# A change to a kernel

A Trainium2 kernel in Tile. Each change is traced through the code before it is run; then its result is given, and at the end why.

## The inputs

From the reference program:

~~~python
kernel_name = 'mk_xattn_seq_d1_seqx_r4_95ed9b'
~~~

The reference program's inputs, by name, type and shape:

~~~text
x: float32 [4, 512, 512]
ctx_2048: float32 [4, 512, 512]
mask_BxS2_bf1: bool [4, 512]
L0_xattn_ln1_w: float32 [512]
L0_xattn_ln1_b: float32 [512]
L0_xattn_q_w: float32 [512, 512]
L0_xattn_q_b: float32 [512]
L0_xattn_k_w: float32 [512, 512]
L0_xattn_k_b: float32 [512]
L0_xattn_v_w: float32 [512, 512]
L0_xattn_v_b: float32 [512]
L0_xattn_cproj_w: float32 [512, 512]
L0_xattn_cproj_b: float32 [512]
L0_xattn_ln2_w: float32 [512]
L0_xattn_ln2_b: float32 [512]
L0_xattn_fc_w: float32 [512, 2048]
L0_xattn_fc_b: float32 [2048]
L0_xattn_proj_w: float32 [2048, 512]
L0_xattn_proj_b: float32 [512]
~~~

## The kernel

This version passes the check below.

~~~python
from contextlib import ExitStack
import numpy as np
import concourse.bass as bass
import concourse.tile as tile
from concourse import mybir
from concourse.bass import ts
from concourse.masks import make_identity
from concourse._compat import with_exitstack
F32 = mybir.dt.float32
U8 = mybir.dt.uint8
AF = mybir.ActivationFunctionType
ALU = mybir.AluOpType
PSUM = bass.MemoryType.PSUM
FMAX = float(np.finfo(np.float32).max)
EPS = 1e-5
P = 128
B, L, D, H = 4, 512, 512, 16
HD = D // H
INNER = 4 * D
NT = L // P
ND = D // P
NG = ND
HG = H // NG
NF = INNER // P
LN1W, LN1B, QB, KB, LN2W, LN2B, FCB = 0, 4, 8, 12, 16, 20, 24
NVEC = 24 + NF
@with_exitstack
def xattn_block(ctx: ExitStack, tc: tile.TileContext, x, enc, mask, q_w, k_w, v_w, c_w, fc_w, p_w, vecs, rows, out):
    nc = tc.nc
    scale = float(np.float32(1.0) / np.sqrt(HD).astype(np.float32))
    const = ctx.enter_context(tc.tile_pool(name="const", bufs=1))
    hpool = ctx.enter_context(tc.tile_pool(name="hidden", bufs=1))
    actp = ctx.enter_context(tc.tile_pool(name="act", bufs=2))
    small = ctx.enter_context(tc.tile_pool(name="small", bufs=4))
    ps_tp = ctx.enter_context(tc.tile_pool(name="ps_tp", bufs=2, space=PSUM))
    ps_acc = ctx.enter_context(tc.tile_pool(name="ps_acc", bufs=3, space=PSUM))
    ident = const.tile([P, P], F32, tag="ident", name="ident")
    make_identity(nc, ident)
    eps = const.tile([P, 1], F32, tag="eps", name="eps")
    nc.vector.memset(eps, EPS)
    vec = const.tile([P, NVEC], F32, tag="vec", name="vec")
    row = const.tile([P, 3, D], F32, tag="row", name="row")
    fcw = const.tile([P, ND, INNER], F32, tag="fcw", name="fcw")
    hid = [hpool.tile([P, NT, D], F32, tag=f"hid{b}", name=f"hid{b}") for b in range(B)]
    turn = [0]
    def evacuate(dst, src):
        turn[0] ^= 1
        if turn[0]:
            nc.vector.tensor_copy(dst, src)
        else:
            nc.scalar.copy(dst, src)
    def ln_stats(b, which):
        mv = small.tile([P, NT, 2], F32, tag="mv", name=f"mv{which}_{b}")
        for t in range(NT):
            st = small.tile([P, 6], F32, tag="st", name=f"st{which}_{b}_{t}")
            nc.vector.bn_stats(st, hid[b][:, t, :])
            nc.vector.bn_aggr(mv[:, t, :], st)
        sd = small.tile([P, NT], F32, tag="sd", name=f"sd{which}_{b}")
        nc.scalar.activation(sd, mv[:, :, 1], AF.Sqrt, bias=eps, scale=1.0)
        rs = small.tile([P, NT], F32, tag="rs", name=f"rs{which}_{b}")
        nc.vector.reciprocal(rs, sd)
        return mv, rs
    def ln_tile(b, t, which, stats, dst):
        mv, rs = stats
        w, bi = (LN1W, LN1B) if which == 1 else (LN2W, LN2B)
        xn = actp.tile([P, D], F32, tag="xn", name=f"xn{which}_{b}_{t}")
        nc.vector.tensor_scalar(xn, hid[b][:, t, :], mv[:, t, 0:1], rs[:, t : t + 1], ALU.subtract, ALU.mult)
        tp = ps_tp.tile([P, ND, P], F32, tag="tp", name=f"tpx{which}_{b}_{t}")
        for d in range(ND):
            nc.tensor.transpose(tp[:, d, :], xn[:, ts(d, P)], ident)
        on_dve = t % 2
        for d in range(ND):
            o = dst[:, d, ts(t, P)]
            wd, bd = vec[:, w + d : w + d + 1], vec[:, bi + d : bi + d + 1]
            if on_dve:
                nc.vector.tensor_scalar(o, tp[:, d, :], wd, bd, ALU.mult, ALU.add)
            else:
                nc.scalar.activation(o, tp[:, d, :], AF.Identity, bias=bd, scale=wd)
        nc.gpsimd.tensor_tensor(hid[b][:, t, :], hid[b][:, t, :], row[:, which, :], ALU.add)
    def act_T(b, which):
        return actp.tile([P, ND, L], F32, tag="actT", name=f"actT{which}_{b}")
    yT = {}
    def ln2_pieces(b):
        state = {}
        def first():
            yT[b] = act_T(b, 2)
            state["st"] = ln_stats(b, 2)
        return [first] + [lambda t=t: ln_tile(b, t, 2, state["st"], yT[b]) for t in range(NT)]
    with ExitStack() as actx:
        wp = actx.enter_context(tc.tile_pool(name="wp", bufs=1))
        kv = actx.enter_context(tc.tile_pool(name="kv", bufs=2))
        raw = actx.enter_context(tc.tile_pool(name="raw", bufs=4))
        one = actx.enter_context(tc.tile_pool(name="one", bufs=1))
        prob = actx.enter_context(tc.tile_pool(name="prob", bufs=8))
        ps_sc = actx.enter_context(tc.tile_pool(name="ps_sc", bufs=3, space=PSUM))
        wq, wk, wv, wc = (wp.tile([P, ND, D], F32, tag=n, name=n) for n in ("wq", "wk", "wv", "wc"))
        m8 = wp.tile([P, B, L], U8, tag="m8", name="m8")
        def load_x(b):
            for t in range(NT):
                nc.sync.dma_start(out=hid[b][:, t, :], in_=x[b, ts(t, P), :])
        encs = {}
        def load_enc(b):
            for t in range(NT):
                e = raw.tile([P, D], F32, tag="enc", name=f"enc_{b}_{t}")
                nc.sync.dma_start(out=e, in_=enc[b, ts(t, P), :])
                encs[b, t] = e
        def load_w(dst, src):
            nc.gpsimd.dma_start(out=dst, in_=src.rearrange("(c p) n -> p c n", p=P))
        load_enc(0)
        nc.sync.dma_start(out=vec, in_=vecs)
        nc.sync.dma_start(out=row, in_=rows[None, :, :].broadcast_to([P, 3, D]))
        load_x(0)
        nc.sync.dma_start(out=m8, in_=mask[None, :, :].broadcast_to([P, B, L]))
        load_w(wv, v_w)
        load_w(wk, k_w)
        load_w(wq, q_w)
        for b in range(1, B):
            load_x(b)
        load_w(wc, c_w)
        load_w(fcw, fc_w)
        S = {}
        def prep_enc(b, t):
            if t == 0:
                S["eT", b] = actp.tile([P, ND, L], F32, tag="actT", name=f"encT_{b}")
                S["V", b] = kv.tile([P, NT, D], F32, tag="V", name=f"V_{b}")
            eT = S["eT", b]
            tp = ps_tp.tile([P, ND, P], F32, tag="tp", name=f"tpe_{b}_{t}")
            for d in range(ND):
                nc.tensor.transpose(tp[:, d, :], encs[b, t][:, ts(d, P)], ident)
            evacuate(eT[:, :, ts(t, P)], tp)
            acc = ps_acc.tile([P, D], F32, tag="acc", name=f"accv_{b}_{t}")
            for d in range(ND):
                nc.tensor.matmul(acc, eT[:, d, ts(t, P)], wv[:, d, :], start=(d == 0), stop=(d == ND - 1))
            nc.vector.tensor_tensor(S["V", b][:, t, :], acc, row[:, 0, :], ALU.add)
        def prep_x(b, t):
            if t == 0:
                S["xT", b] = act_T(b, 1)
                S["st", b] = ln_stats(b, 1)
                mb = kv.tile([P, L], F32, tag="mb", name=f"mb_{b}")
                nc.vector.tensor_scalar(mb, m8[:, b, :], 0.0, FMAX, ALU.is_equal, ALU.mult)
                S["mb", b] = mb
            ln_tile(b, t, 1, S["st", b], S["xT", b])
        def prep_k(b, g):
            kT = kv.tile([P, L], F32, tag="kT", name=f"kT_{b}_{g}")
            acc = ps_acc.tile([P, L], F32, tag="acc", name=f"acck_{b}_{g}")
            for d in range(ND):
                nc.tensor.matmul(acc, wk[:, d, ts(g, P)], S["eT", b][:, d, :], start=(d == 0), stop=(d == ND - 1))
            nc.scalar.activation(kT, acc, AF.Identity, bias=vec[:, KB + g : KB + g + 1], scale=1.0)
            S["kT", b, g] = kT
        def prep_q(b, g):
            qT = kv.tile([P, L], F32, tag="qT", name=f"qT_{b}_{g}")
            acc = ps_acc.tile([P, L], F32, tag="acc", name=f"accq_{b}_{g}")
            for d in range(ND):
                nc.tensor.matmul(acc, wq[:, d, ts(g, P)], S["xT", b][:, d, :], start=(d == 0), stop=(d == ND - 1))
            nc.vector.tensor_scalar(qT, acc, vec[:, QB + g : QB + g + 1], -scale, ALU.add, ALU.mult)
            S["qT", b, g] = qT
        def prep_batch(b):
            return (
                [lambda t=t: prep_enc(b, t) for t in range(NT)]
                + [lambda t=t: prep_x(b, t) for t in range(NT)]
                + [lambda: prep_k(b, 0), lambda: prep_q(b, 0)]
            )
        def softmax(b, g, qt):
            if qt == 0:
                S["sums", b, g] = small.tile([P, NT, HG], F32, tag="sums", name=f"sums_{b}_{g}")
            qT, kT, sums = S["qT", b, g], S["kT", b, g], S["sums", b, g]
            scs = []
            for h in range(HG):
                sc = ps_sc.tile([P, L], F32, tag="sc", name=f"sc_{b}_{g}_{qt}_{h}")
                r = slice(h * HD, (h + 1) * HD)
                nc.tensor.matmul(sc, qT[r, ts(qt, P)], kT[r, :], start=True, stop=True)
                scs.append(sc)
            ps = []
            for h in range(HG):
                s = prob.tile([P, L], F32, tag="s", name=f"s_{b}_{g}_{qt}_{h}")
                mn = small.tile([P, 1], F32, tag="mn", name=f"mn_{b}_{g}_{qt}_{h}")
                nc.vector.tensor_tensor_reduce(
                    out=s, in0=scs[h], in1=S["mb", b], scale=1.0, scalar=FMAX,
                    op0=ALU.add, op1=ALU.min, accum_out=mn,
                )
                nc.scalar.activation(s, s, AF.Exp, bias=mn, scale=-1.0, accum_out=sums[:, qt, h : h + 1])
                ps.append(s)
            return ps
        def attend(b, g, qt, ps):
            if qt == 0:
                S["av", b, g] = ps_acc.tile([P, L], F32, tag="acc", name=f"av_{b}_{g}")
            av, V = S["av", b, g], S["V", b]
            pT = kv.tile([P, HG, NT, P], F32, tag="pT", name=f"pT_{b}_{g}_{qt}")
            for h in range(HG):
                tp = ps_tp.tile([P, NT, P], F32, tag="tp", name=f"tpp_{b}_{g}_{qt}_{h}")
                for c in range(NT):
                    nc.tensor.transpose(tp[:, c, :], ps[h][:, ts(c, P)], ident)
                evacuate(pT[:, h, :, :], tp)
            for c in range(NT):
                for h in range(HG):
                    nc.tensor.matmul(
                        av[h * HD : (h + 1) * HD, ts(qt, P)],
                        V[:, c, g * P + h * HD : g * P + (h + 1) * HD],
                        pT[:, h, c, :],
                        start=(c == 0),
                        stop=(c == NT - 1),
                    )
            if qt == NT - 1:
                normalize(b, g)
        def normalize(b, g):
            if g == 0:
                S["oT", b] = one.tile([P, NG, L], F32, tag="oT", name=f"oT_{b}")
            rs = small.tile([P, NT * HG], F32, tag="rsum", name=f"rsum_{b}_{g}")
            nc.vector.reciprocal(rs, S["sums", b, g].rearrange("p t h -> p (t h)"))
            rr = one.tile([P, NT * HG, HD], F32, tag="rr", name=f"rr_{b}_{g}")
            nc.vector.tensor_copy(rr, rs[:, :, None].broadcast_to([P, NT * HG, HD]))
            rrf = rr.rearrange("p a d -> p (a d)")
            tp = ps_tp.tile([P, NT, P], F32, tag="tp", name=f"tpr_{b}_{g}")
            for t in range(NT):
                nc.tensor.transpose(tp[:, t, :], rrf[:, ts(t, P)], ident)
            rb = one.tile([P, L], F32, tag="rb", name=f"rb_{b}_{g}")
            nc.scalar.copy(rb, tp.rearrange("p t q -> p (t q)"))
            nc.vector.tensor_tensor(S["oT", b][:, g, :], S["av", b, g], rb, ALU.mult)
        def cproj(b, t):
            acc = ps_acc.tile([P, D], F32, tag="acc", name=f"accc_{b}_{t}")
            for g in range(NG):
                nc.tensor.matmul(acc, S["oT", b][:, g, ts(t, P)], wc[:, g, :], start=(g == 0), stop=(g == NG - 1))
            nc.vector.tensor_tensor(hid[b][:, t, :], acc, hid[b][:, t, :], ALU.add)
        for piece in prep_batch(0):
            piece()
        late = []
        pending = None
        for b in range(B):
            for g in range(NG):
                if g == 0 and b + 1 < B:
                    load_enc(b + 1)
                if g + 1 < NG:
                    fill = [lambda b=b, g=g: prep_k(b, g + 1), lambda b=b, g=g: prep_q(b, g + 1)]
                elif b + 1 < B:
                    fill = prep_batch(b + 1)
                else:
                    fill = ln2_pieces(0)
                for qt in range(NT):
                    ps = softmax(b, g, qt)
                    if pending:
                        attend(*pending)
                    pending = (b, g, qt, ps)
                    if qt == 0:
                        fill = late + fill
                        late = []
                    n = -(-len(fill) // (NT - qt))
                    for piece in fill[:n]:
                        piece()
                    fill = fill[n:]
            late = [lambda b=b, t=t: cproj(b, t) for t in range(NT)]
        attend(*pending)
        for piece in late:
            piece()
    mp = ctx.enter_context(tc.tile_pool(name="mlp", bufs=1))
    gp = ctx.enter_context(tc.tile_pool(name="gelu", bufs=2))
    op = ctx.enter_context(tc.tile_pool(name="outs", bufs=3))
    ps_fc = ctx.enter_context(tc.tile_pool(name="ps_fc", bufs=3, space=PSUM))
    pw = mp.tile([P, NF, D], F32, tag="pw", name="pw")
    for i in range(4):
        nc.gpsimd.dma_start(
            out=pw[:, ts(i, NF // 4), :],
            in_=p_w[i * INNER // 4 : (i + 1) * INNER // 4, :].rearrange("(c p) n -> p c n", p=P),
        )
    for b in range(B):
        gT = gp.tile([P, NF, L], F32, tag="gT", name=f"gT_{b}")
        for f in range(NF):
            acc = ps_fc.tile([P, L], F32, tag="fc", name=f"accf_{b}_{f}")
            for d in range(ND):
                nc.tensor.matmul(acc, fcw[:, d, ts(f, P)], yT[b][:, d, :], start=(d == 0), stop=(d == ND - 1))
            nc.scalar.activation(gT[:, f, :], acc, AF.Gelu_apprx_tanh, bias=vec[:, FCB + f : FCB + f + 1], scale=1.0)
        if b + 1 < B:
            for piece in ln2_pieces(b + 1):
                piece()
        for t in range(NT):
            acc = ps_acc.tile([P, D], F32, tag="acc", name=f"accp_{b}_{t}")
            for f in range(NF):
                nc.tensor.matmul(acc, gT[:, f, ts(t, P)], pw[:, f, :], start=(f == 0), stop=(f == NF - 1))
            o = op.tile([P, D], F32, tag="o", name=f"o_{b}_{t}")
            nc.vector.tensor_tensor(o, acc, hid[b][:, t, :], ALU.add)
            nc.sync.dma_start(out=out[b, ts(t, P), :], in_=o)
def kernel(**inputs):
    import concourse.bacc as bacc
    from concourse.bass_utils import run_bass_kernel_spmd
    a = {k.replace("L0_xattn_", ""): np.ascontiguousarray(v) for k, v in inputs.items()}
    def chunks(v):
        return v.reshape(-1, P).T
    arrays = {
        "x": a["x"],
        "enc": a["ctx_2048"],
        "mask": a["mask_BxS2_bf1"].view(np.uint8),
        "q_w": a["q_w"],
        "k_w": a["k_w"],
        "v_w": a["v_w"],
        "c_w": a["cproj_w"],
        "fc_w": a["fc_w"],
        "p_w": a["proj_w"],
        "vecs": np.ascontiguousarray(
            np.concatenate([chunks(a[n]) for n in ("ln1_w", "ln1_b", "q_b", "k_b", "ln2_w", "ln2_b", "fc_b")], axis=1)
        ),
        "rows": np.stack([a["v_b"], a["cproj_b"], a["proj_b"]]),
    }
    arrays = {f"{n}_dram": v for n, v in arrays.items()}
    nc = bacc.Bacc("TRN2", target_bir_lowering=False, num_devices=1)
    args = [
        nc.dram_tensor(n, v.shape, mybir.dt.from_np(v.dtype), kind="ExternalInput").ap() for n, v in arrays.items()
    ]
    args.append(nc.dram_tensor("out_dram", (B, L, D), F32, kind="ExternalOutput").ap())
    with tile.TileContext(nc) as tc:
        xattn_block(tc, *args)
    r = run_bass_kernel_spmd(nc, [arrays], core_ids=[0])
    return r.results[0]["out_dram"]
~~~

## The check

Each version is built for the chip and then run in the instruction-level simulator with its race detector on. The run must end, and the outputs must be finite and agree with the reference within bounds. A version can fail by a data race, a semaphore race, a deadlock, NaN or inf, wrong values, a read of memory that it has not written, or a refusal by the build. The simulator fills memory that was never written with NaN and refuses most reads of bytes that still belong to an earlier tile. Tile gives a tile its slot at its first write; tiles of one tag take their slots in the order in which the code first writes them, while other ready work may be reordered; a deadlock over slots is found when the kernel is built. The race detector takes semaphore waits and drains, with what follows from them, as order. Queue order serves between TensorE's matmuls and transposes, except in the row-tile case below; on another engine it does not order a compute instruction's write after an earlier compute instruction's read, whatever the distance. It also counts as data races, when nothing orders them, two engines on one PSUM bank and 32-partition quadrant, reads included; two matmuls from different row tiles of one tiling mode into one bank and quadrant; and two Pool instructions in which different Q7 cores both read or both write the same 16 partitions, the cores being counted from each operand's start partition. A wait on an engine's compute instruction covers its earlier compute instructions. Most reads of SBUF or PSUM bytes last written under another tensor's name are refused, padding included.

## Change 1, to the kernel above

~~~diff
--- before.py
+++ after.py
@@ -22,277 +22,344 @@
 NG = ND
 HG = H // NG
 NF = INNER // P
+NQ = 4
+FQ = NF // NQ
+NI = P // HD
+NJ = L // HD
 LN1W, LN1B, QB, KB, LN2W, LN2B, FCB = 0, 4, 8, 12, 16, 20, 24
 NVEC = 24 + NF
 @with_exitstack
-def xattn_block(ctx: ExitStack, tc: tile.TileContext, x, enc, mask, q_w, k_w, v_w, c_w, fc_w, p_w, vecs, rows, out):
+def xattn_block(ctx: ExitStack, tc: tile.TileContext, x, encT, mask, q_w, k_w, v_w, c_w, fc_w, p_w, vecs, rows, out):
     nc = tc.nc
     scale = float(np.float32(1.0) / np.sqrt(HD).astype(np.float32))
     const = ctx.enter_context(tc.tile_pool(name="const", bufs=1))
-    hpool = ctx.enter_context(tc.tile_pool(name="hidden", bufs=1))
-    actp = ctx.enter_context(tc.tile_pool(name="act", bufs=2))
+    one = ctx.enter_context(tc.tile_pool(name="one", bufs=1))
+    two = ctx.enter_context(tc.tile_pool(name="two", bufs=2))
+    tiles = ctx.enter_context(tc.tile_pool(name="tiles", bufs=4))
+    hidp = ctx.enter_context(tc.tile_pool(name="hidp", bufs=6))
     small = ctx.enter_context(tc.tile_pool(name="small", bufs=4))
-    ps_tp = ctx.enter_context(tc.tile_pool(name="ps_tp", bufs=2, space=PSUM))
-    ps_acc = ctx.enter_context(tc.tile_pool(name="ps_acc", bufs=3, space=PSUM))
+    ps_big = ctx.enter_context(tc.tile_pool(name="ps_big", bufs=1, space=PSUM))
+    ps_acc = ctx.enter_context(tc.tile_pool(name="ps_acc", bufs=4, space=PSUM))
+    ctx.enter_context(tc.manual_schedule())
     ident = const.tile([P, P], F32, tag="ident", name="ident")
-    make_identity(nc, ident)
-    eps = const.tile([P, 1], F32, tag="eps", name="eps")
-    nc.vector.memset(eps, EPS)
     vec = const.tile([P, NVEC], F32, tag="vec", name="vec")
     row = const.tile([P, 3, D], F32, tag="row", name="row")
-    fcw = const.tile([P, ND, INNER], F32, tag="fcw", name="fcw")
-    hid = [hpool.tile([P, NT, D], F32, tag=f"hid{b}", name=f"hid{b}") for b in range(B)]
-    turn = [0]
-    def evacuate(dst, src):
-        turn[0] ^= 1
-        if turn[0]:
-            nc.vector.tensor_copy(dst, src)
+    m8 = const.tile([P, B, L], U8, tag="m8", name="m8")
+    nhalf = const.tile([P, NT], F32, tag="nhalf", name="nhalf")
+    wq, wk, wv, wc = (const.tile([P, ND, D], F32, tag=n, name=n) for n in ("wq", "wk", "wv", "wc"))
+    S = {}
+    def acc_tile(name):
+        return ps_acc.tile([P, D], F32, tag="acc", name=name)
+    def ln_stat(key, t, src):
+        if t == 0:
+            S["mv", key] = small.tile([P, NT, 2], F32, tag="mv", name=f"mv{key[0]}_{key[1]}")
+        st = small.tile([P, 6], F32, tag="st", name=f"st{key[0]}_{key[1]}_{t}")
+        nc.vector.bn_stats(st, src)
+        nc.vector.bn_aggr(S["mv", key][:, t, :], st)
+    def ln_rs(key):
+        ve = small.tile([P, NT], F32, tag="ve", name=f"ve{key[0]}_{key[1]}")
+        nc.gpsimd.tensor_scalar(ve, S["mv", key][:, :, 1], EPS, 1.0, ALU.add, ALU.mult)
+        rs = small.tile([P, NT], F32, tag="rs", name=f"rs{key[0]}_{key[1]}")
+        nc.gpsimd.tensor_tensor(rs, ve, nhalf, ALU.pow)
+        S["rs", key] = rs
+    def ln_norm(key, t, dst, src):
+        nc.vector.tensor_scalar(
+            dst, src, S["mv", key][:, t, 0:1], S["rs", key][:, t : t + 1], ALU.subtract, ALU.mult
+        )
+    def ln_turn(key, d, xn, dst):
+        w, bi = (LN1W, LN1B) if key[0] == 1 else (LN2W, LN2B)
+        tp = acc_tile(f"tp{key[0]}_{key[1]}_{d}")
+        for t in range(NT):
+            nc.tensor.transpose(tp[:, ts(t, P)], xn[t][:, ts(d, P)], ident)
+        wd, bd = vec[:, w + d : w + d + 1], vec[:, bi + d : bi + d + 1]
+        if d % 2:
+            nc.vector.tensor_scalar(dst[:, d, :], tp, wd, bd, ALU.mult, ALU.add)
         else:
-            nc.scalar.copy(dst, src)
-    def ln_stats(b, which):
-        mv = small.tile([P, NT, 2], F32, tag="mv", name=f"mv{which}_{b}")
-        for t in range(NT):
-            st = small.tile([P, 6], F32, tag="st", name=f"st{which}_{b}_{t}")
-            nc.vector.bn_stats(st, hid[b][:, t, :])
-            nc.vector.bn_aggr(mv[:, t, :], st)
-        sd = small.tile([P, NT], F32, tag="sd", name=f"sd{which}_{b}")
-        nc.scalar.activation(sd, mv[:, :, 1], AF.Sqrt, bias=eps, scale=1.0)
-        rs = small.tile([P, NT], F32, tag="rs", name=f"rs{which}_{b}")
-        nc.vector.reciprocal(rs, sd)
-        return mv, rs
-    def ln_tile(b, t, which, stats, dst):
-        mv, rs = stats
-        w, bi = (LN1W, LN1B) if which == 1 else (LN2W, LN2B)
-        xn = actp.tile([P, D], F32, tag="xn", name=f"xn{which}_{b}_{t}")
-        nc.vector.tensor_scalar(xn, hid[b][:, t, :], mv[:, t, 0:1], rs[:, t : t + 1], ALU.subtract, ALU.mult)
-        tp = ps_tp.tile([P, ND, P], F32, tag="tp", name=f"tpx{which}_{b}_{t}")
+            nc.scalar.activation(dst[:, d, :], tp, AF.Identity, bias=bd, scale=wd)
+    def load_enc(b):
+        S["eT", b] = one.tile([P, ND, L], F32, tag="encT", name=f"encT_{b}")
         for d in range(ND):
-            nc.tensor.transpose(tp[:, d, :], xn[:, ts(d, P)], ident)
-        on_dve = t % 2
+            nc.sync.dma_start(out=S["eT", b][:, d, :], in_=encT[b, ts(d, P), :])
+    def load_x(b):
+        S["xn", b] = [tiles.tile([P, D], F32, tag="xn", name=f"xn1_{b}_{t}") for t in range(NT)]
+        for t in range(NT):
+            nc.sync.dma_start(out=S["xn", b][t], in_=x[b, ts(t, P), :])
+    def ln1(b):
+        xn = S["xn", b]
+        for t in range(NT):
+            ln_stat((1, b), t, xn[t])
+        ln_rs((1, b))
+        for t in range(NT):
+            ln_norm((1, b), t, xn[t], xn[t])
+    def ln1_turn(b, d):
+        if d == 0:
+            S["xT", b] = one.tile([P, ND, L], F32, tag="xT", name=f"xT_{b}")
+        ln_turn((1, b), d, S["xn", b], S["xT", b])
+    def make_mb(b):
+        mb = two.tile([P, L], F32, tag="mb", name=f"mb_{b}")
+        nc.vector.tensor_scalar(mb, m8[:, b, :], 0.0, FMAX, ALU.is_equal, ALU.mult)
+        S["mb", b] = mb
+    def prep_k(b, g):
+        kT = two.tile([P, L], F32, tag="kT", name=f"kT_{b}_{g}")
+        acc = acc_tile(f"acck_{b}_{g}")
         for d in range(ND):
-            o = dst[:, d, ts(t, P)]
-            wd, bd = vec[:, w + d : w + d + 1], vec[:, bi + d : bi + d + 1]
-            if on_dve:
-                nc.vector.tensor_scalar(o, tp[:, d, :], wd, bd, ALU.mult, ALU.add)
-            else:
-                nc.scalar.activation(o, tp[:, d, :], AF.Identity, bias=bd, scale=wd)
-        nc.gpsimd.tensor_tensor(hid[b][:, t, :], hid[b][:, t, :], row[:, which, :], ALU.add)
-    def act_T(b, which):
-        return actp.tile([P, ND, L], F32, tag="actT", name=f"actT{which}_{b}")
-    yT = {}
-    def ln2_pieces(b):
-        state = {}
-        def first():
-            yT[b] = act_T(b, 2)
-            state["st"] = ln_stats(b, 2)
-        return [first] + [lambda t=t: ln_tile(b, t, 2, state["st"], yT[b]) for t in range(NT)]
-    with ExitStack() as actx:
-        wp = actx.enter_context(tc.tile_pool(name="wp", bufs=1))
-        kv = actx.enter_context(tc.tile_pool(name="kv", bufs=2))
-        raw = actx.enter_context(tc.tile_pool(name="raw", bufs=4))
-        one = actx.enter_context(tc.tile_pool(name="one", bufs=1))
-        prob = actx.enter_context(tc.tile_pool(name="prob", bufs=8))
-        ps_sc = actx.enter_context(tc.tile_pool(name="ps_sc", bufs=3, space=PSUM))
-        wq, wk, wv, wc = (wp.tile([P, ND, D], F32, tag=n, name=n) for n in ("wq", "wk", "wv", "wc"))
-        m8 = wp.tile([P, B, L], U8, tag="m8", name="m8")
-        def load_x(b):
+            nc.tensor.matmul(acc, wk[:, d, ts(g, P)], S["eT", b][:, d, :], start=(d == 0), stop=(d == ND - 1))
+        nc.scalar.activation(kT, acc, AF.Identity, bias=vec[:, KB + g : KB + g + 1], scale=1.0)
+        S["kT", b, g] = kT
+    def prep_q(b, g):
+        qT = two.tile([P, L], F32, tag="qT", name=f"qT_{b}_{g}")
+        acc = acc_tile(f"accq_{b}_{g}")
+        for d in range(ND):
+            nc.tensor.matmul(acc, wq[:, d, ts(g, P)], S["xT", b][:, d, :], start=(d == 0), stop=(d == ND - 1))
+        nc.vector.tensor_scalar(qT, acc, vec[:, QB + g : QB + g + 1], -scale, ALU.add, ALU.mult)
+        S["qT", b, g] = qT
+    def prep_v(b, g):
+        vst = two.tile([P, NT, P], F32, tag="vst", name=f"vst_{b}_{g}")
+        acc = acc_tile(f"accv_{b}_{g}")
+        for t in range(NT):
+            for d in range(ND):
+                nc.tensor.matmul(
+                    acc[:, ts(t, P)], S["eT", b][:, d, ts(t, P)], wv[:, d, ts(g, P)],
+                    start=(d == 0), stop=(d == ND - 1),
+                )
+        bias = row[:, 0, ts(g, P)]
+        nc.vector.tensor_tensor(
+            vst, acc.rearrange("p (t f) -> p t f", t=NT), bias[:, None, :].broadcast_to([P, NT, P]), ALU.add
+        )
+        vr = two.tile([P, NT, NI, P], F32, tag="vr", name=f"vr_{b}_{g}")
+        for i in range(NI):
             for t in range(NT):
-                nc.sync.dma_start(out=hid[b][:, t, :], in_=x[b, ts(t, P), :])
-        encs = {}
-        def load_enc(b):
-            for t in range(NT):
-                e = raw.tile([P, D], F32, tag="enc", name=f"enc_{b}_{t}")
-                nc.sync.dma_start(out=e, in_=enc[b, ts(t, P), :])
-                encs[b, t] = e
-        def load_w(dst, src):
-            nc.gpsimd.dma_start(out=dst, in_=src.rearrange("(c p) n -> p c n", p=P))
-        load_enc(0)
-        nc.sync.dma_start(out=vec, in_=vecs)
-        nc.sync.dma_start(out=row, in_=rows[None, :, :].broadcast_to([P, 3, D]))
-        load_x(0)
-        nc.sync.dma_start(out=m8, in_=mask[None, :, :].broadcast_to([P, B, L]))
-        load_w(wv, v_w)
-        load_w(wk, k_w)
-        load_w(wq, q_w)
-        for b in range(1, B):
-            load_x(b)
-        load_w(wc, c_w)
-        load_w(fcw, fc_w)
-        S = {}
-        def prep_enc(b, t):
-            if t == 0:
-                S["eT", b] = actp.tile([P, ND, L], F32, tag="actT", name=f"encT_{b}")
-                S["V", b] = kv.tile([P, NT, D], F32, tag="V", name=f"V_{b}")
-            eT = S["eT", b]
-            tp = ps_tp.tile([P, ND, P], F32, tag="tp", name=f"tpe_{b}_{t}")
-            for d in range(ND):
-                nc.tensor.transpose(tp[:, d, :], encs[b, t][:, ts(d, P)], ident)
-            evacuate(eT[:, :, ts(t, P)], tp)
-            acc = ps_acc.tile([P, D], F32, tag="acc", name=f"accv_{b}_{t}")
-            for d in range(ND):
-                nc.tensor.matmul(acc, eT[:, d, ts(t, P)], wv[:, d, :], start=(d == 0), stop=(d == ND - 1))
-            nc.vector.tensor_tensor(S["V", b][:, t, :], acc, row[:, 0, :], ALU.add)
-        def prep_x(b, t):
-            if t == 0:
-                S["xT", b] = act_T(b, 1)
-                S["st", b] = ln_stats(b, 1)
-                mb = kv.tile([P, L], F32, tag="mb", name=f"mb_{b}")
-                nc.vector.tensor_scalar(mb, m8[:, b, :], 0.0, FMAX, ALU.is_equal, ALU.mult)
-                S["mb", b] = mb
-            ln_tile(b, t, 1, S["st", b], S["xT", b])
-        def prep_k(b, g):
-            kT = kv.tile([P, L], F32, tag="kT", name=f"kT_{b}_{g}")
-            acc = ps_acc.tile([P, L], F32, tag="acc", name=f"acck_{b}_{g}")
-            for d in range(ND):
-                nc.tensor.matmul(acc, wk[:, d, ts(g, P)], S["eT", b][:, d, :], start=(d == 0), stop=(d == ND - 1))
-            nc.scalar.activation(kT, acc, AF.Identity, bias=vec[:, KB + g : KB + g + 1], scale=1.0)
-            S["kT", b, g] = kT
-        def prep_q(b, g):
-            qT = kv.tile([P, L], F32, tag="qT", name=f"qT_{b}_{g}")
-            acc = ps_acc.tile([P, L], F32, tag="acc", name=f"accq_{b}_{g}")
-            for d in range(ND):
-                nc.tensor.matmul(acc, wq[:, d, ts(g, P)], S["xT", b][:, d, :], start=(d == 0), stop=(d == ND - 1))
-            nc.vector.tensor_scalar(qT, acc, vec[:, QB + g : QB + g + 1], -scale, ALU.add, ALU.mult)
-            S["qT", b, g] = qT
-        def prep_batch(b):
-            return (
-                [lambda t=t: prep_enc(b, t) for t in range(NT)]
-                + [lambda t=t: prep_x(b, t) for t in range(NT)]
-                + [lambda: prep_k(b, 0), lambda: prep_q(b, 0)]
+                nc.sync.dma_start(
+                    out=vr[ts(i, HD), t, :, :], in_=vst[:, t, :].rearrange("(j k) f -> k j f", k=HD)
+                )
+        S["vr", b, g] = vr.rearrange("p t j f -> p (t j) f")
+    def scores(b, g, qt):
+        if qt == 0:
+            S["sums", b, g] = small.tile([P, NT, HG], F32, tag="sums", name=f"sums_{b}_{g}")
+        qT, kT, sums = S["qT", b, g], S["kT", b, g], S["sums", b, g]
+        sc = ps_big.tile([P, HG, L], F32, tag="big", name=f"sc_{b}_{g}_{qt}")
+        for h in range(HG):
+            r = slice(h * HD, (h + 1) * HD)
+            nc.tensor.matmul(sc[:, h, :], qT[r, ts(qt, P)], kT[r, :], start=True, stop=True)
+        ps = []
+        for h in range(HG):
+            s = tiles.tile([P, L], F32, tag="s", name=f"s_{b}_{g}_{qt}_{h}")
+            mn = small.tile([P, 1], F32, tag="mn", name=f"mn_{b}_{g}_{qt}_{h}")
+            nc.vector.tensor_tensor_reduce(
+                out=s, in0=sc[:, h, :], in1=S["mb", b], scale=1.0, scalar=FMAX,
+                op0=ALU.add, op1=ALU.min, accum_out=mn,
             )
-        def softmax(b, g, qt):
-            if qt == 0:
-                S["sums", b, g] = small.tile([P, NT, HG], F32, tag="sums", name=f"sums_{b}_{g}")
-            qT, kT, sums = S["qT", b, g], S["kT", b, g], S["sums", b, g]
-            scs = []
-            for h in range(HG):
-                sc = ps_sc.tile([P, L], F32, tag="sc", name=f"sc_{b}_{g}_{qt}_{h}")
-                r = slice(h * HD, (h + 1) * HD)
-                nc.tensor.matmul(sc, qT[r, ts(qt, P)], kT[r, :], start=True, stop=True)
-                scs.append(sc)
-            ps = []
-            for h in range(HG):
-                s = prob.tile([P, L], F32, tag="s", name=f"s_{b}_{g}_{qt}_{h}")
-                mn = small.tile([P, 1], F32, tag="mn", name=f"mn_{b}_{g}_{qt}_{h}")
-                nc.vector.tensor_tensor_reduce(
-                    out=s, in0=scs[h], in1=S["mb", b], scale=1.0, scalar=FMAX,
-                    op0=ALU.add, op1=ALU.min, accum_out=mn,
-                )
-                nc.scalar.activation(s, s, AF.Exp, bias=mn, scale=-1.0, accum_out=sums[:, qt, h : h + 1])
-                ps.append(s)
-            return ps
-        def attend(b, g, qt, ps):
-            if qt == 0:
-                S["av", b, g] = ps_acc.tile([P, L], F32, tag="acc", name=f"av_{b}_{g}")
-            av, V = S["av", b, g], S["V", b]
-            pT = kv.tile([P, HG, NT, P], F32, tag="pT", name=f"pT_{b}_{g}_{qt}")
-            for h in range(HG):
-                tp = ps_tp.tile([P, NT, P], F32, tag="tp", name=f"tpp_{b}_{g}_{qt}_{h}")
-                for c in range(NT):
-                    nc.tensor.transpose(tp[:, c, :], ps[h][:, ts(c, P)], ident)
-                evacuate(pT[:, h, :, :], tp)
-            for c in range(NT):
+            nc.scalar.activation(s, s, AF.Exp, bias=mn, scale=-1.0, accum_out=sums[:, qt, h : h + 1])
+            ps.append(s)
+        S["ps", b, g, qt] = ps
+    def turn(b, g, qt):
+        if qt == 0:
+            S["pT", b, g] = one.tile([P, HG, NT, L], F32, tag="pT", name=f"pT_{b}_{g}")
+        for h in range(HG):
+            nc.vector.transpose(S["pT", b, g][:, h, qt, :], S["ps", b, g, qt][h])
+    def attend(b, g):
+        if g == 0:
+            S["oT", b] = one.tile([P, NG, L], F32, tag="oT", name=f"oT_{b}")
+        rs = small.tile([P, NT * HG], F32, tag="rsum", name=f"rsum_{b}_{g}")
+        nc.vector.reciprocal(rs, S["sums", b, g].rearrange("p t h -> p (t h)"))
+        rr = one.tile([P, NT * HG, HD], F32, tag="rr", name=f"rr_{b}_{g}")
+        nc.vector.tensor_copy(rr, rs[:, :, None].broadcast_to([P, NT * HG, HD]))
+        rrf = rr.rearrange("p a d -> p (a d)")
+        tp = acc_tile(f"tpr_{b}_{g}")
+        for t in range(NT):
+            nc.tensor.transpose(tp[:, ts(t, P)], rrf[:, ts(t, P)], ident)
+        rb = one.tile([P, L], F32, tag="rb", name=f"rb_{b}_{g}")
+        nc.scalar.copy(rb, tp)
+        vr, pT = S["vr", b, g], S["pT", b, g]
+        av = ps_big.tile([P, NI, L], F32, tag="big", name=f"av_{b}_{g}")
+        for j in range(NJ):
+            for i in range(NI):
                 for h in range(HG):
                     nc.tensor.matmul(
-                        av[h * HD : (h + 1) * HD, ts(qt, P)],
-                        V[:, c, g * P + h * HD : g * P + (h + 1) * HD],
-                        pT[:, h, c, :],
-                        start=(c == 0),
-                        stop=(c == NT - 1),
+                        av[ts(h, HD), i, :P].rearrange("p (t q) -> p t q", t=NT),
+                        vr[ts(i, HD), j, ts(h, HD)],
+                        pT[ts(i, HD), h, :, ts(j, HD)],
+                        start=(j == 0), stop=(j == NJ - 1),
                     )
-            if qt == NT - 1:
-                normalize(b, g)
-        def normalize(b, g):
-            if g == 0:
-                S["oT", b] = one.tile([P, NG, L], F32, tag="oT", name=f"oT_{b}")
-            rs = small.tile([P, NT * HG], F32, tag="rsum", name=f"rsum_{b}_{g}")
-            nc.vector.reciprocal(rs, S["sums", b, g].rearrange("p t h -> p (t h)"))
-            rr = one.tile([P, NT * HG, HD], F32, tag="rr", name=f"rr_{b}_{g}")
-            nc.vector.tensor_copy(rr, rs[:, :, None].broadcast_to([P, NT * HG, HD]))
-            rrf = rr.rearrange("p a d -> p (a d)")
-            tp = ps_tp.tile([P, NT, P], F32, tag="tp", name=f"tpr_{b}_{g}")
-            for t in range(NT):
-                nc.tensor.transpose(tp[:, t, :], rrf[:, ts(t, P)], ident)
-            rb = one.tile([P, L], F32, tag="rb", name=f"rb_{b}_{g}")
-            nc.scalar.copy(rb, tp.rearrange("p t q -> p (t q)"))
-            nc.vector.tensor_tensor(S["oT", b][:, g, :], S["av", b, g], rb, ALU.mult)
-        def cproj(b, t):
-            acc = ps_acc.tile([P, D], F32, tag="acc", name=f"accc_{b}_{t}")
-            for g in range(NG):
-                nc.tensor.matmul(acc, S["oT", b][:, g, ts(t, P)], wc[:, g, :], start=(g == 0), stop=(g == NG - 1))
-            nc.vector.tensor_tensor(hid[b][:, t, :], acc, hid[b][:, t, :], ALU.add)
-        for piece in prep_batch(0):
-            piece()
-        late = []
-        pending = None
-        for b in range(B):
-            for g in range(NG):
-                if g == 0 and b + 1 < B:
-                    load_enc(b + 1)
-                if g + 1 < NG:
-                    fill = [lambda b=b, g=g: prep_k(b, g + 1), lambda b=b, g=g: prep_q(b, g + 1)]
-                elif b + 1 < B:
-                    fill = prep_batch(b + 1)
+        for i in range(NI):
+            o = S["oT", b][:, g, :].rearrange("p (t i q) -> p i t q", t=NT, i=NI)[:, i]
+            r = rb.rearrange("p (t i q) -> p i t q", t=NT, i=NI)[:, i]
+            nc.vector.tensor_tensor(o, av[:, i, :P].rearrange("p (t q) -> p t q", t=NT), r, ALU.mult)
+    def load_hid(b):
+        S["hid", b] = [hidp.tile([P, D], F32, tag="hid", name=f"hid_{b}_{t}") for t in range(NT)]
+        for t in range(NT):
+            nc.sync.dma_start(out=S["hid", b][t], in_=x[b, ts(t, P), :])
+            nc.gpsimd.tensor_tensor(S["hid", b][t], S["hid", b][t], row[:, 1, :], ALU.add)
+    def cproj(b, t):
+        acc = acc_tile(f"accc_{b}_{t}")
+        for g in range(NG):
+            nc.tensor.matmul(acc, S["oT", b][:, g, ts(t, P)], wc[:, g, :], start=(g == 0), stop=(g == NG - 1))
+        h = S["hid", b][t]
+        nc.vector.tensor_tensor(h, acc, h, ALU.add)
+        ln_stat((2, b), t, h)
+    def ln2(b):
+        ln_rs((2, b))
+        S["yn", b] = [tiles.tile([P, D], F32, tag="xn", name=f"xn2_{b}_{t}") for t in range(NT)]
+        for t in range(NT):
+            h = S["hid", b][t]
+            ln_norm((2, b), t, S["yn", b][t], h)
+            nc.gpsimd.tensor_tensor(h, h, row[:, 2, :], ALU.add)
+    def ln2_turn(b, d):
+        if d == 0:
+            S["yT", b] = one.tile([P, ND, L], F32, tag="yT", name=f"yT_{b}")
+        ln_turn((2, b), d, S["yn", b], S["yT", b])
+    def load_fc(b, f):
+        S["fw", b, f] = tiles.tile([P, ND, P], F32, tag="fw", name=f"fw_{b}_{f}")
+        nc.sync.dma_start(out=S["fw", b, f], in_=fc_w[:, f, :, :])
+    def load_p(b, f):
+        S["pw", b, f] = tiles.tile([P, D], F32, tag="pw", name=f"pw_{b}_{f}")
+        nc.sync.dma_start(out=S["pw", b, f], in_=p_w[ts(f, P), :])
+    def fc(b, f):
+        q, k = divmod(f, FQ)
+        if f == 0:
+            for e in range(3):
+                load_fc(b, e)
+        if f + 3 < NF:
+            load_fc(b, f + 3)
+        if k == 0:
+            S["gT", b, q] = two.tile([P, FQ, L], F32, tag="gT", name=f"gT_{b}_{q}")
+        acc = acc_tile(f"accf_{b}_{f}")
+        for d in range(ND):
+            nc.tensor.matmul(acc, S["fw", b, f][:, d, :], S["yT", b][:, d, :], start=(d == 0), stop=(d == ND - 1))
+        nc.scalar.activation(
+            S["gT", b, q][:, k, :], acc, AF.Gelu_apprx_tanh, bias=vec[:, FCB + f : FCB + f + 1], scale=1.0
+        )
+    def load_ps(b, q):
+        for k in range(FQ):
+            load_p(b, q * FQ + k)
+    def proj(b, q, t):
+        acc = acc_tile(f"accp_{b}_{q}_{t}")
+        for k in range(FQ):
+            nc.tensor.matmul(
+                acc, S["gT", b, q][:, k, ts(t, P)], S["pw", b, q * FQ + k], start=(k == 0), stop=(k == FQ - 1)
+            )
+        h = S["hid", b][t]
+        nc.vector.tensor_tensor(h, acc, h, ALU.add)
+        if q == NQ - 1:
+            nc.sync.dma_start(out=out[b, ts(t, P), :], in_=h)
+    CHAIN, TURN = 3.4, 0.5
+    def A(b, g):
+        return [
+            (CHAIN, lambda: prep_k(b, g)),
+            (CHAIN, lambda: prep_q(b, g)),
+            (CHAIN, lambda: prep_v(b, g)),
+        ]
+    def C(b):
+        return [(CHAIN, lambda t=t: cproj(b, t)) for t in range(NT)]
+    def turns1(b):
+        return [(TURN, lambda d=d: ln1_turn(b, d)) for d in range(ND)]
+    def turns2(b):
+        return [(TURN, lambda d=d: ln2_turn(b, d)) for d in range(ND)]
+    def FC(b, q):
+        return [(CHAIN, lambda f=f: fc(b, f)) for f in range(q * FQ, (q + 1) * FQ)]
+    def PJ(b, q):
+        return [(0.0, lambda: load_ps(b, q))] + [(CHAIN, lambda t=t: proj(b, q, t)) for t in range(NT)]
+    def do(fn):
+        return [(0.0, fn)]
+    def run(work, budget=None):
+        spent = 0.0
+        while work and (budget is None or spent + work[0][0] / 2 <= budget):
+            cost, fn = work.pop(0)
+            fn()
+            spent += cost
+    nc.sync.dma_start(out=vec, in_=vecs)
+    load_enc(0)
+    nc.scalar.dma_start(out=wk, in_=k_w)
+    load_x(0)
+    nc.scalar.dma_start(out=wv, in_=v_w)
+    nc.sync.dma_start(out=row, in_=rows[None, :, :].broadcast_to([P, 3, D]))
+    nc.scalar.dma_start(out=wq, in_=q_w)
+    nc.sync.dma_start(out=m8, in_=mask[None, :, :].broadcast_to([P, B, L]))
+    nc.scalar.dma_start(out=wc, in_=c_w)
+    make_identity(nc, ident)
+    nc.gpsimd.memset(nhalf, -0.5)
+    prep_k(0, 0)
+    ln1(0)
+    prep_v(0, 0)
+    run(turns1(0))
+    make_mb(0)
+    prep_q(0, 0)
+    for b in range(B):
+        last = b == B - 1
+        for g in range(NG):
+            if g < NG - 1:
+                nxt = A(b, g + 1)
+            else:
+                nxt = [] if last else A(b + 1, 0)
+            if b == 0:
+                pre, post = nxt[:2], nxt[2:]
+                if g == NG - 1:
+                    pre = do(lambda: make_mb(1)) + turns1(1) + pre
+            elif g == 0:
+                pre = PJ(b - 2, 3) if b > 1 else nxt[:2]
+                post = C(b - 1) + do(lambda: ln2(b - 1)) + (nxt if b > 1 else nxt[2:]) + turns2(b - 1)
+            elif g == 1:
+                pre = FC(b - 1, 0)
+                post = nxt + FC(b - 1, 1)
+                pre, post = pre[:3], pre[3:] + post
+            elif g == 2:
+                pre = PJ(b - 1, 0)
+                post = nxt + FC(b - 1, 2)
+                pre, post = pre[:4], pre[4:] + post
+            else:
+                pre = PJ(b - 1, 1)
+                post = [] if last else do(lambda: make_mb(b + 1)) + turns1(b + 1)
+                post += FC(b - 1, 3) + nxt + PJ(b - 1, 2)
+                pre, post = pre[:4], pre[4:] + post
+            if g == 2 and not last:
+                post += do(lambda: load_x(b + 1)) + do(lambda: load_enc(b + 1)) + do(lambda: ln1(b + 1))
+            product = b or g
+            if not product:
+                pre, post = [], pre + post
+            share = sum(c for c, _ in post) / NT
+            for qt in range(NT):
+                scores(b, g, qt)
+                if qt == 0 and product:
+                    run(pre)
+                    attend(*((b, g - 1) if g else (b - 1, NG - 1)))
+                    turn(b, g, 0)
+                    if g == 0:
+                        load_hid(b - 1)
+                    run(post, share)
                 else:
-                    fill = ln2_pieces(0)
-                for qt in range(NT):
-                    ps = softmax(b, g, qt)
-                    if pending:
-                        attend(*pending)
-                    pending = (b, g, qt, ps)
-                    if qt == 0:
-                        fill = late + fill
-                        late = []
-                    n = -(-len(fill) // (NT - qt))
-                    for piece in fill[:n]:
-                        piece()
-                    fill = fill[n:]
-            late = [lambda b=b, t=t: cproj(b, t) for t in range(NT)]
-        attend(*pending)
-        for piece in late:
-            piece()
-    mp = ctx.enter_context(tc.tile_pool(name="mlp", bufs=1))
-    gp = ctx.enter_context(tc.tile_pool(name="gelu", bufs=2))
-    op = ctx.enter_context(tc.tile_pool(name="outs", bufs=3))
-    ps_fc = ctx.enter_context(tc.tile_pool(name="ps_fc", bufs=3, space=PSUM))
-    pw = mp.tile([P, NF, D], F32, tag="pw", name="pw")
-    for i in range(4):
-        nc.gpsimd.dma_start(
-            out=pw[:, ts(i, NF // 4), :],
-            in_=p_w[i * INNER // 4 : (i + 1) * INNER // 4, :].rearrange("(c p) n -> p c n", p=P),
-        )
-    for b in range(B):
-        gT = gp.tile([P, NF, L], F32, tag="gT", name=f"gT_{b}")
-        for f in range(NF):
-            acc = ps_fc.tile([P, L], F32, tag="fc", name=f"accf_{b}_{f}")
-            for d in range(ND):
-                nc.tensor.matmul(acc, fcw[:, d, ts(f, P)], yT[b][:, d, :], start=(d == 0), stop=(d == ND - 1))
-            nc.scalar.activation(gT[:, f, :], acc, AF.Gelu_apprx_tanh, bias=vec[:, FCB + f : FCB + f + 1], scale=1.0)
-        if b + 1 < B:
-            for piece in ln2_pieces(b + 1):
-                piece()
-        for t in range(NT):
-            acc = ps_acc.tile([P, D], F32, tag="acc", name=f"accp_{b}_{t}")
-            for f in range(NF):
-                nc.tensor.matmul(acc, gT[:, f, ts(t, P)], pw[:, f, :], start=(f == 0), stop=(f == NF - 1))
-            o = op.tile([P, D], F32, tag="o", name=f"o_{b}_{t}")
-            nc.vector.tensor_tensor(o, acc, hid[b][:, t, :], ALU.add)
-            nc.sync.dma_start(out=out[b, ts(t, P), :], in_=o)
+                    run(post, share / 2)
+                    turn(b, g, qt)
+                    run(post, share / 2)
+            run(post)
+    b = B - 1
+    attend(b, NG - 1)
+    load_hid(b)
+    run(C(b))
+    ln2(b)
+    run(PJ(b - 1, 3))
+    run(turns2(b))
+    run(FC(b, 0))
+    for q in range(NQ):
+        if q + 1 < NQ:
+            run(FC(b, q + 1))
+        run(PJ(b, q))
 def kernel(**inputs):
     import concourse.bacc as bacc
     from concourse.bass_utils import run_bass_kernel_spmd
     a = {k.replace("L0_xattn_", ""): np.ascontiguousarray(v) for k, v in inputs.items()}
     def chunks(v):
         return v.reshape(-1, P).T
+    def by_partition(w):
+        return np.ascontiguousarray(w.reshape(-1, P, w.shape[1]).transpose(1, 0, 2))
     arrays = {
         "x": a["x"],
-        "enc": a["ctx_2048"],
+        "encT": np.ascontiguousarray(a["ctx_2048"].transpose(0, 2, 1)),
         "mask": a["mask_BxS2_bf1"].view(np.uint8),
-        "q_w": a["q_w"],
-        "k_w": a["k_w"],
-        "v_w": a["v_w"],
-        "c_w": a["cproj_w"],
-        "fc_w": a["fc_w"],
+        "q_w": by_partition(a["q_w"]),
+        "k_w": by_partition(a["k_w"]),
+        "v_w": by_partition(a["v_w"]),
+        "c_w": by_partition(a["cproj_w"]),
+        "fc_w": np.ascontiguousarray(a["fc_w"].reshape(ND, P, NF, P).transpose(1, 2, 0, 3)),
         "p_w": a["proj_w"],
         "vecs": np.ascontiguousarray(
             np.concatenate([chunks(a[n]) for n in ("ln1_w", "ln1_b", "q_b", "k_b", "ln2_w", "ln2_b", "fc_b")], axis=1)
~~~

### Trace

1. Hunks in diff order.
 - Constants: NQ=4, FQ=4, NI=4, NJ=16.
 - Pools: `one`, `two`, `tiles` (4), `hidp` (6), `small` (4), `ps_big` (1), `ps_acc` (4), then `tc.manual_schedule()`.
 - LayerNorm: rstd by Pool `pow`, transposes by d into an `acc` tile.
 - Loads: encoder arrives transposed (`encT`), x lands in tag `xn`, and x is loaded again into tag `hid`.
 - `prep_v`: V is built per group in `vst`, then 16 DMAs regroup it into `vr`.
 - `scores`/`turn`/`attend`: one 4-bank PSUM tile, Vector 32x32 transposes into `pT`, row and column tiled matmuls.
 - MLP: streamed `fw` and `pw`, `proj` accumulating into `hid`, output DMA from `hid`.
 - Driver: `pre`/`post` lists per (b, g), then a tail for b=3. The host rearranges weights.

2. PSUM. `ps_big` holds [P, 4, 512] fp32, 8 KiB, which is 4 banks. `acc` takes 4 banks. Total is 8 of 8.

3. SBUF bytes per partition.
 - const: 512+160+6144+2048+16+32768 = 41648.
 - `one`: encT, xT, oT, yT 8192 each, pT 32768, rr and rb 2048 each = 69632.
 - `two`: mb, kT, qT, vst 2048 each, vr and gT 8192 each = 24576, doubled 49152.
 - `tiles`: 4 tags x 2048 x 4 = 32768.
 - `hidp`: 6 x 2048 = 12288.
 - small: about 1.2 KiB.
 The sum is near 206700 bytes, under the roughly 208 KiB (212992) the Trainium skill on SBUF leaves. It fits.

4. Do row tiles share a bank? In `scores`, head h reads partitions 32h.. and writes `sc[:, h, :]`, bank h. In `attend`, `vr[ts(i, HD), ...]` is row tile i and writes `av[ts(h, HD), i, :P]`, bank i. Each row tile keeps its own bank, and different h fall in different quadrants. `start=(j == 0)` clears one bank and quadrant per (i, h), as the Trainium skill on PSUM measures. Closed.

5. Is the attention index right? The Vector transpose gives `pT[32i+k, h, qt, 32j+q] = s[32i+q, 32j+k]`. For i=0, j=0 and for i=3, j=15 the matmul contracts key 32j+k for queries 32i+q. The output view `(t i q)` selected at i matches query t*128+32i+q. The index holds if `vr[32i+k, j, f]` is V at key 32j+k.

6. Does `vr` receive that? The source is `vst[:, t, :].rearrange("(j k) f -> k j f", k=HD)`: dim 0 is k at one partition per step, dim 1 is j at 32 partitions. The Trainium skill on DMA warns that an SBUF-side pattern whose later dim steps whole partitions builds and mis-addresses, the step being applied inside the partition. With a 2048-byte row, j=1 would read 64 KiB further along the same partition, which is not `vst`. This is a real hazard; whether the simulator follows it is not shown by the printed lines. It would appear in the run, after the build.

7. Slots under one program order, small tags. `s`: four tiles are written per qt and `turn` reads all four before the next `scores`. `sc` at qt=0 is read before `av` takes the single `big` slot, and `av` is read before `sc` at qt=1. `pT` (1 slot): `attend(b, g-1)` precedes `turn(b, g, 0)`. `kT`, `qT`: g+1 takes the slot of g-1. `vr`: `prep_v(g+1)` is in `post`, after `attend(g-1)`. All close.

8. Larger tags. `encT` and `xn` for b+1 load at the end of g=2, after `A(b, 3)` and after `turns2(b-1)`. `xT(b+1)` is written at g=3, after `prep_q(b, 3)`. `oT`: `C(b-1)` runs at g=0, and `attend(b, 0)` runs at g=1. `gT` has 2 slots: FC0, FC1, PJ0, FC2, PJ1, FC3, PJ2, PJ3, so at most two live. `fw`: three ahead plus the current one, 4 slots. `pw`: `load_ps` q follows `proj` q-1. No cycle here.

9. Tag `hid`, 6 slots, four tiles per batch, live from `load_hid` to the output DMA in `proj(b, 3, t)`. At b=1, g=0 `load_hid(0)` takes slots 0-3. At b=2, g=0, `pre = PJ(b - 2, 3)` runs PJ(0,3), whose output DMAs end hid_0; then `load_hid(1)` follows. At b=3, g=0 PJ(1,3) ends hid_1, then `load_hid(2)`. In the loop every earlier tile has its last read ahead of the new load.

10. Does the tail keep that order? During b=3 the lists run FC(2,0), FC(2,1), PJ(2,0), FC(2,2), PJ(2,1), FC(2,3), PJ(2,2). PJ(2,3) is left. The tail is `attend(b, NG - 1)`, `load_hid(b)`, `run(C(b))`, `ln2(b)`, `run(PJ(b - 1, 3))`. All four hid_2 tiles are live at `load_hid(3)`, as `proj(2, 3, t)` still adds into them and sends them out. That needs 8 slots of 6.

11. Following it: hid_3_0 and hid_3_1 take the two free slots. hid_3_2 is first written by `nc.sync.dma_start(out=S["hid", b][t], ...)` and needs the slot of hid_2_0. That slot is released only after `nc.sync.dma_start(out=out[b, ts(t, P), :], in_=h)` of `proj(2, 3, 0)`, which stands later on the same sync queue. The Vector add feeding that output also stands behind `cproj(3, 2)`'s add, which reads hid_3_2. Both queues close the cycle.

12. Could reordering open it? An ordinary schedule could bring PJ(2,3) forward: accc_3_2 and accc_3_3 hold two of four `acc` slots, leaving two for `accp`. But `ctx.enter_context(tc.manual_schedule())` is entered before any instruction, and the code is laid out as a fixed interleaving. Its body is not printed; by its name the traced order stands, and in that order the release is behind the wait.

13. Other new operands: Pool `pow` works on SBUF only; `nhalf` and `ident` are written before use; Vector reads one PSUM input per instruction. In `load_hid`, the Pool add follows its DMA through the tile dependency.

14. Weighing: the slot cycle on `hid` is independent of data and would be met while building, before any simulated DMA. The partition-stepping source of `vr` ranks second, as its effect depends on how the simulator addresses it. The forecast is a deadlock at `load_hid(3)`.

Verdict before the run: it deadlocks (chance of passing: 7 in 100).

### Result

The version deadlocked.

~~~text
DeadlockException: Deadlock detected!
Tile hid_3_2_8162 (needed by I-8168, InstDMACopy from kernel.py::191) is waiting for a slot of tag 'hid' of pool 'hidp' (bufs=6); all of that tag's slots are held by hid_2_0_6222, hid_2_1_6223, hid_2_2_6224, hid_2_3_6225, hid_3_0_8160, hid_3_1_8161.
If the tiles on a line above must be live at the same time, raise bufs= for their tag or give some of them another tag.
  line 375, in kernel: with tile.TileContext(nc) as tc:
~~~

## Trying a fix

Steps 10 and 11 found this fault. The message's hid_3_2, waiting on `bufs=6`, is their third tile; hid_2_0 to hid_2_3, hid_3_0 and hid_3_1 are the holders. The tail must run `PJ(b - 1, 3)` before `load_hid(b)`, as the loop does.

~~~diff
--- before.py
+++ after.py
@@ -334,8 +334,8 @@
     b = B - 1
     attend(b, NG - 1)
+    run(PJ(b - 1, 3))
     load_hid(b)
     run(C(b))
     ln2(b)
-    run(PJ(b - 1, 3))
     run(turns2(b))
     run(FC(b, 0))
~~~

The four output DMAs of batch 2 now precede the loads of batch 3, so at most four `hid` tiles are needed at once. No space is added, and `gT` and `pw` keep their order. The remaining risk is the partition-stepping source of `vr`, which the build failure hid and which may give wrong values; another hidden race is possible. A pass is more likely than not. Chance of passing: 72 in 100.

The patched version was refused by the build.

~~~text
ValueError: I-163: the build refuses the DMA traced at kernel.py:132. Dim 1 of its source access pattern on vst_0_0_143, [[512, 32], [16384, 4], [1, 128]] ([step, count] in elements), steps 32 partitions, but only dim 0's step may select partitions of SB. Step partitions in dim 0 only: reorder the other side of the copy instead, or issue one DMA for each step of dim 1.
  line 377, in kernel: r = run_bass_kernel_spmd(nc, [arrays], core_ids=[0])
~~~

### A second try, on top of the first

The slot deadlock is gone, and the fault it hid now shows: the first patch was right for its fault. The message names vst_0_0_143: [512, 32] is `k`, [16384, 4] is `j`, and 16384 elements are 32 rows of `NT * P` = 512, so `j` steps partitions in dim 1. The view `rearrange("(j k) f -> k j f", k=HD)` in `prep_v`, added by change 1, makes it; step 6 had named this hazard. A repair must take each 32-partition block of `vst` by dim 0. Reordering the other side cannot help, since `vr` is in SBUF too and all four blocks share its partitions 32i to 32i+31. One DMA per (i, j) can carry all `t` as a free dim, which keeps 16 DMAs per group. No other printed DMA has such a view.

~~~diff
--- before.py
+++ after.py
@@ -129,8 +129,6 @@
         vr = two.tile([P, NT, NI, P], F32, tag="vr", name=f"vr_{b}_{g}")
         for i in range(NI):
-            for t in range(NT):
-                nc.sync.dma_start(
-                    out=vr[ts(i, HD), t, :, :], in_=vst[:, t, :].rearrange("(j k) f -> k j f", k=HD)
-                )
+            for j in range(NI):
+                nc.sync.dma_start(out=vr[ts(i, HD), :, j, :], in_=vst[ts(j, HD), :, :])
         S["vr", b, g] = vr.rearrange("p t j f -> p (t j) f")
     def scores(b, g, qt):
~~~

Each DMA now has shape 32 by 4 by 128 on both sides, with partitions in dim 0 alone. It puts `vst[32j+k, t]` into `vr[32i+k, t, j]`, the key order that the matmul needs, and the 16 DMAs cover `vr` once. No space or slot changes. Races or values that the refusal hid, chiefly in the row-tiled matmuls of `attend`, remain the risk, but step 4 holds, so a pass is likely. Chance of passing: 80 in 100.

The patched version passed the check.

The run confirms both repairs together in the simulator; the patched version was not run on a chip. The second patch cures the refusal: each DMA of `vr` selects partitions by dim 0 alone, still 16 per group. The first cures the slot cycle but gives up the work of `PJ(b - 1, 3)` between `ln2(b)` and `run(turns2(b))`. `bufs=8` on `hidp` would keep that order for 4096 more bytes per partition.

## Why change 1 failed

The check states the rule for the deadlock: a tile takes its slot at its first write, so the last use of the slot's earlier tile has to be able to come first. Before the change each batch had its own tag, `hid{b}`, and no batch's `hid` waited for another's slot.

The refusal of the build has a second rule, which the Trainium skill on DMA gives too: on the SBUF side of a DMA only dim 0 selects partitions, and a later step runs inside the partition. Before the change V went from the PSUM tile of the matmuls through one Vector add into `V`, with no SBUF-to-SBUF DMA.

On a chip. The build stops while the instructions are being ordered, so no program exists and nothing reaches a chip.

The trace in hindsight. The forecast of a deadlock at `load_hid(3)` was right. Steps 9 to 11 decided it and hold: the loop frees a batch first, the tail does not.

Step 12 rested on the name `manual_schedule`, whose body is not printed; the result agrees with its reading that PJ(2, 3) was not brought forward.

Step 6 rightly named a second hazard, the later dim of the `vst` source that steps 32 partitions. It expected the effect in the run, after the build, and step 14 made that effect depend on how the simulator addresses the source. Both were wrong there: once the deadlock was gone, the build itself refused that DMA. The patched version has no such pattern.

To carry over. Where a rotating pool holds fewer slots than two batches need, compare the loop's order of last use and next load with the order in the epilogue, and count the live tiles at each first write. On the SBUF side of a DMA, let dim 0 alone select partitions.
